# A change to a kernel

A Trainium2 kernel in Tile. Each change is traced through the code before it is run; then its result is given, and at the end why.

## The inputs

The reference program's inputs, by name, type and shape:

~~~text
x: float32 [4096, 256]
adj: int32 [4096, 4096]
L0_gnn_W: float32 [256, 256]
L0_gnn_b_W: float32 [256]
L0_gnn_a_vec: float32 [512]
L0_gnn_b_a: float32 [1]
L1_gnn_W: float32 [256, 256]
L1_gnn_a: float32 [512, 1]
L2_gnn_W: float32 [4, 256, 64]
L2_gnn_a: float32 [4, 128]
L3_gnn_W: float32 [256, 256]
L3_gnn_a: float32 [512, 1]
L3_gnn_wtrans: float32 [512, 256]
~~~

## The kernel

This version passes the check below. Parts that the changes do not touch are left out, as marked.

~~~python
from contextlib import ExitStack
import concourse.bass as bass
import concourse.tile as tile
from concourse import mybir
from concourse.masks import make_identity
from concourse._compat import with_exitstack
F32 = mybir.dt.float32
F16 = mybir.dt.float16
U8 = mybir.dt.uint8
I32 = mybir.dt.int32
AF = mybir.ActivationFunctionType
ALU = mybir.AluOpType
AX = mybir.AxisListType
PSUM = bass.MemoryType.PSUM
P = 128
N = 4096
D = 256
NT = N // P
IB = 512
NIB = N // IB
IT = IB // P
CH = 4
NCH = NT // CH
SLOPE = 0.2
EPS = 1e-5
HEADS, DH = 4, 64
@with_exitstack
def dense_layers(ctx: ExitStack, tc: tile.TileContext, a: dict, out: bass.AP):
    nc = tc.nc
    const = ctx.enter_context(tc.tile_pool(name="const", bufs=1))
    gpool = ctx.enter_context(tc.tile_pool(name="g", bufs=1))
    wpool = ctx.enter_context(tc.tile_pool(name="w", bufs=2))
    prep = ctx.enter_context(tc.tile_pool(name="prep", bufs=1))
    mpool = ctx.enter_context(tc.tile_pool(name="mask", bufs=10))
    work = ctx.enter_context(tc.tile_pool(name="work", bufs=6))
    rows = ctx.enter_context(tc.tile_pool(name="rows", bufs=2))
    small = ctx.enter_context(tc.tile_pool(name="small", bufs=2))
    dram = ctx.enter_context(tc.tile_pool(name="dram", bufs=1, space=bass.MemoryType.DRAM))
    ps_acc = ctx.enter_context(tc.tile_pool(name="ps_acc", bufs=5, space=PSUM))
    ps_tp = ctx.enter_context(tc.tile_pool(name="ps_tp", bufs=1, space=PSUM))
    ps_mm = ctx.enter_context(tc.tile_pool(name="ps_mm", bufs=2, space=PSUM))
    ident = const.tile([P, P], F32, name="ident")
    make_identity(nc, ident)
    ones = const.tile([P, P], F32, name="ones")
    nc.gpsimd.memset(ones, 1.0)
    neghalf = const.tile([P, IT], F32, name="neghalf")
    nc.gpsimd.memset(neghalf, -0.5)
    mask_d = [dram.tile([P, NT, IB], U8, name=f"mask_d{ib}", tag=f"mask_d{ib}") for ib in range(NIB)]
    x_d = [
        [dram.tile([IB, D], F32, name=f"x{l}_d{ib}", tag=f"x{l}_d{ib}") for ib in range(NIB)]
        for l in range(3)
    ]
    def block_rows(ap):
        return ap.rearrange("(c p) d -> p c d", p=P)
    def x_rows(l, ib):
        if l == 0:
            return block_rows(a["x"][ib * IB : (ib + 1) * IB, :])
        return block_rows(x_d[l - 1][ib])
    def load_mask(l, ib, c, stage):
        m = mpool.tile([P, CH, IB], U8, name=f"m_{l}_{ib}_{c}", tag="m")
# ... lines 61 to 63 left out
        raw = stage.tile([P, CH, IB], I32, name=f"raw_{ib}_{c}", tag="raw")
# ... lines 65 to 75 left out
    def weights(l):
        L = Layer()
        L.l = l
        L.heads = (1, 1, HEADS, 2)[l]
        ncols = (D + 2, D + 2, D + 2 * HEADS, 2 * D + 4)[l]
        L.w = wpool.tile([P, 2, ncols], F32, name=f"w{l}", tag="w")
        L.bias = None
        if l == 2:
# ... lines 84 to 88 left out
            wt = prep.tile([DH, HEADS, D], F32, name="wt2", tag="wt")
            nc.sync.dma_start(wt, a["L2_WT"].rearrange("h o i -> o h i"))
            av = prep.tile([DH, HEADS, 2], F32, name="av2", tag="av")
            nc.sync.dma_start(av, a["L2_av"])
            ps = ps_mm.tile([P, 2, 2 * HEADS], F32, name="wa2", tag="mm")
# ... lines 94 to 116 left out
        wt = prep.tile([P, 2, D], F32, name=f"wt{l}", tag="wt")
        nc.sync.dma_start(wt, a[srcT].rearrange("(c p) i -> p c i", p=P))
        av = prep.tile([P, 2, 2], F32, name=f"av{l}", tag="av")
        nc.sync.dma_start(av, a[f"L{l}_av"])
        ps = ps_mm.tile([P, 2, 2], F32, name=f"wa{l}", tag="mm")
# ... lines 122 to 138 left out
        if l == 0:
            L.bias = prep.tile([1, D + 2], F32, name="bias0", tag="bias")
            nc.sync.dma_start(L.bias[:, 0:D], a["L0_bW_row"])
            ba = prep.tile([1, 1], F32, name="ba0", tag="ba")
            nc.sync.dma_start(ba, a["L0_ba"])
            bc = prep.tile([P, 2], F32, name="bc0", tag="bc")
            nc.sync.dma_start(bc, a["L0_bW_col"])
            pb = ps_mm.tile([1, 2], F32, name="pb0", tag="mm")
# ... lines 147 to 153 left out
    def node_tiles(L, gc_pool):
        l, H = L.l, L.heads
        tags = (("ga",), ("gb",), ("ga",), ("gb", "gc"))[l]
        L.g = []
        for tag in tags:
            g = (gc_pool if tag == "gc" else gpool).tile(
                [P, NT, D + 1 if tag == "gc" else D + HEADS], F32, name=f"g{l}_{tag}", tag=tag
            )
            L.g.append(g)
        L.st = small.tile([P, NT, 2 * H], F32, name=f"st{l}", tag="st")
        L.c = small.tile([P, NT, H], F32, name=f"c{l}", tag="c")
        L.hs = small.tile([P, 2, NT], F32, name=f"hs{l}", tag="hs")
    def project(L, ib, xb):
        l, H = L.l, L.heads
        mv = small.tile([P, IT, 2], F32, name=f"mv_{l}_{ib}", tag="mv")
        for it in range(IT):
            st6 = small.tile([P, 6], F32, name=f"st6_{l}_{ib}_{it}", tag="st6")
            nc.vector.bn_stats(st6, xb[:, it, :])
            nc.vector.bn_aggr(mv[:, it, :], st6)
        rstd = small.tile([P, IT], F32, name=f"rstd_{l}_{ib}", tag="rstd")
        nc.vector.tensor_scalar(rstd, mv[:, :, 1], EPS, None, op0=ALU.add)
        nc.gpsimd.tensor_tensor(rstd, rstd, neghalf, op=ALU.pow)
        for it in range(IT):
            jt = ib * IT + it
            z = rows.tile([P, D], F32, name=f"z_{l}_{jt}", tag="z")
            nc.vector.tensor_scalar(
                z, xb[:, it, :], mv[:, it, 0:1], rstd[:, it : it + 1], op0=ALU.subtract, op1=ALU.mult
            )
            nc.vector.scalar_tensor_tensor(z, z, 0.0, z, op0=ALU.is_gt, op1=ALU.mult)
            tp = ps_tp.tile([P, 2, P], F32, name=f"hTp_{l}_{jt}", tag="tp")
            for c in range(2):
                nc.tensor.transpose(tp[:, c, :], z[:, c * P : (c + 1) * P], ident)
            hT = rows.tile([P, 2, P], F32, name=f"hT_{l}_{jt}", tag="hT")
            for c in range(2):
                nc.scalar.activation(
                    hT[:, c, :], tp[:, c, :], AF.Identity, accum_out=L.hs[:, c, jt : jt + 1]
                )
            for k in range(2 if l == 3 else 1):
                n = D if k else D + 2 * H
                ps = ps_mm.tile([P, n], F32, name=f"pj_{l}_{jt}_{k}", tag="mm")
                for c in range(2):
                    nc.tensor.matmul(
                        ps,
                        lhsT=hT[:, c, :],
                        rhs=L.w[:, c, k * (D + 4) : k * (D + 4) + n],
                        start=(c == 0),
                        stop=(c == 1 and L.bias is None),
                    )
                if L.bias is not None:
                    nc.tensor.matmul(ps, lhsT=ones[0:1, :], rhs=L.bias, start=False, stop=True)
                g = L.g[k]
                if k == 0:
                    nc.scalar.copy(L.st[:, jt, :], ps[:, D : D + 2 * H])
                    nc.scalar.activation(L.c[:, jt, :], L.st[:, jt, H : 2 * H], AF.Exp, scale=SLOPE - 1.0)
                if l == 2:
                    nc.scalar.activation(g[:, jt, D : D + H], ps[:, D + H : D + 2 * H], AF.Exp)
                    for h in range(H):
                        cols = slice(h * DH, (h + 1) * DH)
                        nc.scalar.activation(
                            g[:, jt, cols], ps[:, cols], AF.Copy, scale=g[:, jt, D + h : D + h + 1]
                        )
                else:
                    nc.scalar.activation(g[:, jt, D : D + 1], L.st[:, jt, H + k : H + k + 1], AF.Exp)
                    nc.scalar.activation(
                        g[:, jt, 0:D], ps[:, 0:D], AF.Copy, scale=g[:, jt, D : D + 1]
                    )
    def column_sums(L):
        L.sums = []
        hs = small.tile([P, 2, 1], F32, name=f"hsum_{L.l}", tag="hsum", bufs=1)
        nc.vector.tensor_reduce(hs, L.hs, AX.X, ALU.add)
        for k in range(len(L.g)):
            ps = ps_mm.tile([P, D], F32, name=f"cs_{L.l}_{k}", tag="mm")
# ... lines 226 to 233 left out
            s = small.tile([P, D + 1], F32, name=f"sum_{L.l}_{k}", tag=f"sum{k}", bufs=1)
            nc.scalar.copy(s[:, 0:D], ps)
            nc.gpsimd.memset(s[:, D : D + 1], float(N))
            if L.bias is not None:
                pb = ps_mm.tile([P, D], F32, name=f"csb_{L.l}", tag="mm")
# ... lines 239 to 243 left out
    def target_rows(L, ib):
        grow = rows.tile([P, L.heads, IB], F32, name=f"grow_{L.l}_{ib}", tag="grow")
        for h in range(L.heads):
            ps = ps_mm.tile([P, IT, P], F32, name=f"sT_{L.l}_{ib}_{h}", tag="mm")
# ... lines 248 to 256 left out
    def weight(L, jt, h, grow, m):
        p = work.tile([P, IB], F32, name=f"p_{L.l}_{h}_{jt}", tag="p")
        op = ALU.min if L.l == 3 and h == 1 else ALU.max
        nc.vector.scalar_tensor_tensor(
            p, grow[:, h, :], L.c[:, jt, h : h + 1], m[:, jt % CH, :], op0=op, op1=ALU.mult
        )
        return p
    def attend(L, ib, h, grow, masks):
        accs = [
            ps_acc.tile([P, D + 1], F32, name=f"acc_{L.l}_{ib}_{h}_{it}", tag="acc")
            for it in range(IT)
        ]
        for jt in range(NT):
# ... lines 270 to 279 left out
    def attend_heads(L, ib, grow, masks):
        accs = [
            ps_acc.tile([P, IB], F32, name=f"acc_{L.l}_{ib}_{k}", tag="acc") for k in range(3)
        ]
        g = L.g[0]
        for jt in range(NT):
# ... lines 286 to 302 left out
    def elu_add(dst, y, x, name):
        n = rows.tile([P, D], F32, name=f"n_{name}", tag="elu_n", bufs=1)
        nc.vector.tensor_scalar(n, y, 0.0, None, op0=ALU.min)
        e = rows.tile([P, D], F32, name=f"ee_{name}", tag="elu_e", bufs=1)
        nc.scalar.activation(e, n, AF.Exp)
        nc.vector.tensor_sub(y, y, n)
        nc.vector.tensor_add(y, y, x)
        nc.vector.scalar_tensor_tensor(dst, e, -1.0, y, op0=ALU.add, op1=ALU.add)
    def heads_end(L, ib, accs, xb, xn):
        o = rows.tile([P, 3, IB], F32, name=f"o_{ib}", tag="o", bufs=1)
        for k in range(3):
            nc.scalar.copy(o[:, k, :], accs[k])
        for it in range(IT):
            tp = ps_tp.tile([P, 3, P], F32, name=f"oT_{ib}_{it}", tag="tp")
            for k in range(3):
                nc.tensor.transpose(tp[:, k, :], o[:, k, it * P : (it + 1) * P], ident)
            rz = small.tile([P, HEADS], F32, name=f"rz_{ib}_{it}", tag="rz4")
# ... lines 320 to 330 left out
    def attend_end(L, ib, h, accs, xb, xn):
        u = f"{L.l}_{ib}_{h}"
        for it in range(IT):
            acc = accs[it]
            y = rows.tile([P, D + 1], F32, name=f"y_{u}_{it}", tag="y")
            empty = small.tile([P, 1], F32, name=f"empty_{u}_{it}", tag="empty")
            nc.vector.tensor_scalar(empty, acc[:, D : D + 1], 0.0, None, op0=ALU.is_equal)
            nc.vector.scalar_tensor_tensor(y, L.sums[h], empty, acc, op0=ALU.mult, op1=ALU.add)
            rz = small.tile([P, 1], F32, name=f"rz_{u}_{it}", tag="rz")
# ... lines 340 to 353 left out
    def run_layer(L, nxt, stage):
# ... lines 355 to 357 left out
        for ib in range(NIB):
            xb = rows.tile([P, IT, D], F32, name=f"xb_{l}_{ib}", tag="xb")
            nc.sync.dma_start(xb, x_rows(l, ib))
            xn = rows.tile([P, IT, D], F32, name=f"xn_{l}_{ib}", tag="xn", bufs=1)
# ... lines 362 to 372 left out
    def next_layer(l, gc_pool=None):
        L = weights(l)
        node_tiles(L, gc_pool)
        return L
    L0 = next_layer(0)
    for ib in range(NIB):
        xb = rows.tile([P, IT, D], F32, name=f"xb_in_{ib}", tag="xb")
        nc.sync.dma_start(xb, x_rows(0, ib))
        project(L0, ib, xb)
    with tc.tile_pool(name="stage", bufs=2) as stage:
# ... lines 383 to 386 left out
    with tc.tile_pool(name="gc", bufs=1) as gc_pool:
# ... lines 388 to 390 left out
DP = CH
JT = NT - DP
TS0 = IT
DENSE = (4, 2, 1, 1)
ORDER = (None, (0, 4, 1, 5, 2, 6, 3, 7), (0, 4, 5, 6, 7, 2, 1, 3), (0, 2, 3, 4, 5, 6, 7, 1))
LISTED0 = 40
CAPS = (25, 17, 15, 13, 12, 11, 11, 10, 10, 9, 9, 9, 8, 8, 8, 8) + (8,) + (7,) * 7 + (6,) * 8
MAXCAP = max(CAPS[TS0:])
OFFS = [sum(CAPS[TS0:T]) for T in range(NT + 1)]
NLIST = OFFS[NT]
HALF = N // 2
LH = (1, 1, HEADS, 2)
PART = (D + 2, D + 2, DH + 2, D + 2)
GW = tuple(h * p for h, p in zip(LH, PART))
LEAD = (0, 2, 3, 6)
@with_exitstack
def list_layers(ctx: ExitStack, tc: tile.TileContext, a: dict, out: bass.AP, flag):
    nc = tc.nc
    const = ctx.enter_context(tc.tile_pool(name="s_const", bufs=1))
    keep = ctx.enter_context(tc.tile_pool(name="s_keep", bufs=1))
    work = ctx.enter_context(tc.tile_pool(name="s_work", bufs=7))
    rows = ctx.enter_context(tc.tile_pool(name="s_rows", bufs=2))
    small = ctx.enter_context(tc.tile_pool(name="s_small", bufs=4))
    dram = ctx.enter_context(tc.tile_pool(name="s_dram", bufs=1, space=bass.MemoryType.DRAM))
    ps_acc = ctx.enter_context(tc.tile_pool(name="s_acc", bufs=6, space=PSUM))
    ps_mm = ctx.enter_context(tc.tile_pool(name="s_mm", bufs=2, space=PSUM))
    ident = const.tile([P, P], F32, name="s_ident")
    make_identity(nc, ident)
    ones = const.tile([P, P], F32, name="s_ones")
    nc.gpsimd.memset(ones, 1.0)
    eps = const.tile([P, 1], F32, name="s_eps")
    nc.gpsimd.memset(eps, EPS)
    minus = const.tile([P, 1], F32, name="s_minus")
    nc.gpsimd.memset(minus, -1.0)
    nc.scalar.preload_act_table_set("natural_log_exp_and_others")
    onesb = const.tile([P, P], F16, name="s_onesb")
    nc.gpsimd.memset(onesb, 1.0)
    tri = const.tile([P, P], F16, name="s_tri")
# ... lines 429 to 431 left out
    places = const.tile([P, NT - TS0], F32, name="places")
    for T in range(TS0, NT):
        nc.gpsimd.memset(places[:, T - TS0 : T - TS0 + 1], float(P * CAPS[T]))
    x = keep.tile([P, NT, D], F32, name="x")
    mpre = keep.tile([P, DP, N], U8, name="mpre")
    mlist = keep.tile([P, NLIST, P], U8, name="mlist")
    den0 = keep.tile([P, NT], F32, name="den0")
    over = keep.tile([P, NT - TS0], F32, name="over")
    mask_t = [dram.tile([N + 1, IB], U8, name=f"mask_t{b}", tag=f"mask_t{b}") for b in range(NIB)]
    table = [dram.tile([N + 1, GW[l]], F32, name=f"table{l}", tag=f"table{l}") for l in range(4)]
    def table_rows(t, jt):
        r0 = jt // CH * CH * P
        r0 += 1 if r0 >= HALF else 0
        return t[r0 : r0 + CH * P, :].rearrange("(p k) d -> p k d", k=CH)
    class Layer:
        pass
    layers = {}
    def weights(l, pool, prep, q):
        L = layers[l] = Layer()
        L.l = l
        L.H, L.part = LH[l], PART[l]
        ncols = D + 3 * L.H + (D if l == 3 else 0)
        L.w = pool.tile([P, 2, ncols], F32, name=f"s_w{l}", tag=f"s_w{l}")
        L.s = small.tile([P, NT, L.H], F32, name=f"s_s{l}", tag=f"s_s{l % 2}", bufs=1)
        L.ready = [False] * NT
        L.bias = None
        L.table = table[l]
        L.made = False
        L.making = make_weights(L, pool, prep, q)
        return L
    def make_weights(L, pool, prep, q):
        l = L.l
        if l == 2:
# ... lines 465 to 469 left out
            wt = prep.tile([DH, HEADS, D], F32, name="s_wt2", tag="wt")
            q.dma_start(wt, a["L2_WT"].rearrange("h o i -> o h i"))
            av = prep.tile([DH, HEADS, 2], F32, name="s_av2", tag="av")
            q.dma_start(av, a["L2_av"])
            yield 15.0
            ps = ps_mm.tile([P, 2, 2 * HEADS], F32, name="s_wa2", tag="mm")
# ... lines 476 to 504 left out
        wt = prep.tile([P, 2, D], F32, name=f"s_wt{l}", tag="wt")
        q.dma_start(wt, a[srcT].rearrange("(c p) i -> p c i", p=P))
        av = prep.tile([P, 2, 2], F32, name=f"s_av{l}", tag="av")
        q.dma_start(av, a[f"L{l}_av"])
        if l == 0:
            L.bias = prep.tile([1, D + 2], F32, name="s_bias0", tag="s_bias")
            q.dma_start(L.bias[:, 0:D], a["L0_bW_row"])
            ba = prep.tile([1, 1], F32, name="s_ba0", tag="ba")
            q.dma_start(ba, a["L0_ba"])
            bc = prep.tile([P, 2], F32, name="s_bc0", tag="bc")
            q.dma_start(bc, a["L0_bW_col"])
        yield 15.0
        ps = ps_mm.tile([P, 2, 2], F32, name=f"s_wa{l}", tag="mm")
# ... lines 518 to 533 left out
        if l == 0:
            pb = ps_mm.tile([1, 2], F32, name="s_pb0", tag="mm")
# ... lines 536 to 541 left out
            pb = ps_mm.tile([P, D + 2], F32, name="s_pbb", tag="mm")
            nc.tensor.matmul(pb, lhsT=ones[0:1, :], rhs=L.bias, start=True, stop=True)
            L.bias = const.tile([P, D + 3], F32, name="s_bias_all")
# ... lines 545 to 548 left out
        L.made = True
    posts, lists_q = [], []
    clock = [0.0]
    def push(queue, work, delay=0.0):
        queue.append([work, clock[0] + delay])
    def pump(queue, n, width=1, force=False):
        k = 0
        while n and k < min(width, len(queue)):
            if queue[k][1] > clock[0] and not force:
                k += 1
                continue
            n -= 1
            try:
                queue[k][1] = clock[0] + (next(queue[k][0]) or 0.0)
            except StopIteration:
                queue.pop(k)
    def ensure(done):
        while not done():
            assert posts
            pump(posts, 1, force=True)
    stored = [-1] * NT
    def node_rows(L, T0):
        u = f"{L.l}_{T0}"
        tiles = (T0, T0 + 1)
        while any(stored[T] < L.l - 1 for T in tiles) or not L.made:
            yield
        mv = small.tile([P, 2, 2], F32, name=f"s_mv_{u}", tag="mv")
        for k, T in enumerate(tiles):
            st6 = small.tile([P, 6], F32, name=f"s_st6_{u}_{k}", tag="st6")
# ... lines 578 to 580 left out
        r = small.tile([P, 3, 2], F32, name=f"s_r_{u}", tag="r")
# ... lines 582 to 584 left out
        for k, T in enumerate(tiles):
            z = rows.tile([P, D], F32, name=f"s_z_{u}_{k}", tag="z", bufs=4)
# ... lines 587 to 596 left out
        for k, T in enumerate(tiles):
            tp = ps_mm.tile([P, 2, P], F32, name=f"s_tp_{u}_{k}", tag="mm")
            for c in range(2):
                nc.tensor.transpose(tp[:, c, :], zs[k][:, c * P : (c + 1) * P], ident)
            hT = rows.tile([P, 2, P], F32, name=f"s_hT_{u}_{k}", tag="hT")
            nc.scalar.copy(hT, tp)
            hTs.append(hT)
            yield
        yield 1.5
        for k, T in enumerate(tiles):
            g = L.rows(T)
            yield from project(L, T, g, hTs[k], r[:, 2, k : k + 1])
            L.ready[T] = True
            if L.l == 0 and T % CH == CH - 1:
                nc.sync.dma_start(table_rows(L.table, T), L.g[:, T - CH + 1 : T + 1, :])
            elif L.l > 0:
                nc.sync.dma_start(table_rows(L.table, T)[:, T % CH, :], g)
    def rows_of(L, pool):
        def f(T):
            if T < DP:
                return L.pre[:, T, :]
            return pool.tile([P, GW[L.l]], F32, name=f"s_g_{L.l}_{T}", tag="gout", bufs=3)
        return f
    def project(L, T, g, hT, r):
        l, H, n = L.l, L.H, L.part
        u = f"{l}_{T}"
        re = small.tile([P, H], F32, name=f"s_re_{u}", tag=f"re{H}")
        parts = g.rearrange("p (h n) -> p h n", h=H)
        for k in range(2 if l == 3 else 1):
            cols = D if k else D + 3 * H
            ps = ps_mm.tile([P, cols], F32, name=f"s_pj_{u}_{k}", tag="mm")
            for c in range(2):
                nc.tensor.matmul(
                    ps,
                    lhsT=hT[:, c, :],
                    rhs=L.w[:, c, k * (D + 6) : k * (D + 6) + cols],
                    start=(c == 0),
                    stop=(c == 1),
                )
            if k == 0:
                t = ps[:, D + H : D + 3 * H]
                if L.bias is not None:
                    for i in range(2):
                        nc.scalar.activation(
                            g[:, D + i : D + i + 1],
                            t[:, i : i + 1],
                            AF.Exp,
                            scale=r,
                            bias=L.bias[:, D + 1 + i : D + 2 + i],
                        )
                    nc.scalar.activation(
                        L.s[:, T, :], ps[:, D : D + H], AF.Identity, scale=r, bias=L.bias[:, D : D + 1]
                    )
                else:
                    nc.scalar.activation(
                        parts[:, :, n - 2 : n], t.rearrange("p (h k) -> p h k", h=H), AF.Exp, scale=r
                    )
                    nc.scalar.activation(L.s[:, T, :], ps[:, D : D + H], AF.Copy, scale=r)
                nc.scalar.activation(re, parts[:, :, n - 2], AF.Copy, scale=r)
            if l == 2:
                nc.vector.tensor_tensor(
                    parts[:, :, 0:DH],
                    ps[:, 0:D].rearrange("p (h o) -> p h o", h=H),
                    re.unsqueeze(2).to_broadcast([P, H, DH]),
                    op=ALU.mult,
                )
            else:
                nc.scalar.activation(parts[:, k, 0:D], ps[:, 0:D], AF.Copy, scale=re[:, k : k + 1])
            yield
    def list_constants(pool):
        place = pool.tile([P, P, JT // 2], F16, name="place")
# ... lines 668 to 670 left out
        lists = pool.tile([P, MAXCAP, JT * IT], F16, name="lists")
# ... lines 672 to 678 left out
        code = pool.tile([P, JT * IT], F16, name="code")
        n = (NT // 2 - DP) * IT
        for part, tiles, base in ((code[:, 0:n], NT // 2 - DP, DP * P - HALF), (code[:, n:], NT // 2, 1)):
# ... lines 682 to 689 left out
        for k in range(2):
            t = pool.tile([P, NT // 2 + JT, IT], F32, name=f"sums_{k}")
# ... lines 692 to 694 left out
    def list_sources(ib, seen, pool, consts):
# ... lines 696 to 698 left out
        used = pool.tile([P, JT, IT], F16, name=f"used_{ib}", tag="used")
# ... lines 700 to 702 left out
        pre = ps_mm.tile([P, 2, JT, IT], F32, name=f"pre_{ib}", tag="mm")
# ... lines 704 to 710 left out
        pos = pool.tile([P, JT, IT], F32, name=f"pos_{ib}", tag="pos")
# ... lines 712 to 725 left out
        posi = pool.tile([P, JT, IT], I32, name=f"posi_{ib}", tag="posi")
        nc.vector.scalar_tensor_tensor(posi, used, -8192.0, pos, op0=ALU.mult, op1=ALU.add)
        yield
        low = pool.tile([P, 2, JT, IT], I32, name=f"low_{ib}", tag="low")
        nc.vector.tensor_scalar(low[:, 0], posi, P - 1, None, op0=ALU.bitwise_and)
        nc.vector.tensor_scalar(low[:, 1], posi, 7, None, op0=ALU.logical_shift_right)
        lof = pool.tile([P, IT, JT], F16, name=f"lof_{ib}", tag="lof")
        nc.vector.tensor_copy(lof, low[:, 0].rearrange("p j t -> p t j"))
        hib = pool.tile([P, n], F16, name=f"hib_{ib}", tag="hib")
        nc.vector.tensor_copy(hib, low[:, 1].rearrange("p j t -> p (j t)"))
        yield
        val = pool.tile([P, MAXCAP, n], F16, name=f"val_{ib}", tag="val")
# ... lines 738 to 743 left out
        for t in range(IT):
            T = ib * IT + t
            cap = CAPS[T]
            ps = None
            for j in range(JT):
                if j % half == 0:
                    first = pool.tile([P, P, half], F16, name=f"first_{T}_{j}", tag="first")
# ... lines 751 to 757 left out
                if ps is None:
                    ps = ps_mm.tile([P, MAXCAP], F32, name=f"idx_ps_{T}", tag="mm")
# ... lines 760 to 768 left out
            idx = keep.tile([P, cap], I32, name=f"idx_{T}", tag=f"idx_{T}")
            nc.vector.tensor_scalar(idx, ps[:, 0:cap], float(HALF), None, op0=ALU.add)
            index[T] = idx
            yield
    index = {}
    masks_of = [
        (T, k)
        for b0, b1 in ((DENSE[0], NIB), (1, DENSE[0]))
        for T in range(b0 * IT, b1 * IT)
        for k in range(CAPS[T])
    ]
    def gather_masks(n, tile=None):
        for T, k in list(masks_of):
            if n and T in index and tile in (None, T):
                nc.gpsimd.indirect_dma_start(
                    out=mlist[:, OFFS[T] + k, :],
                    out_offset=None,
                    in_=mask_t[T // IT],
                    in_offset=bass.IndirectOffsetOnAxis(ap=index[T][:, k : k + 1], axis=0),
                    element_offset=T % IT * P,
                )
                masks_of.remove((T, k))
                n -= 1
    def find_flag():
        bad = small.tile([P, 4], F32, name="bad", tag="bad", bufs=1)
        nc.vector.tensor_reduce(bad[:, 0:1], over, AX.X, ALU.max)
        nc.vector.tensor_reduce(bad[:, 1:2], den0, AX.X, ALU.min)
        nc.vector.tensor_scalar(bad[:, 2:4], bad[:, 0:2], 0.0, None, op0=ALU.is_gt)
        nc.vector.tensor_scalar(bad[:, 3:4], bad[:, 3:4], -1.0, 1.0, op0=ALU.mult, op1=ALU.add)
        nc.vector.tensor_add(bad[:, 2:3], bad[:, 2:3], bad[:, 3:4])
        yield
        ps = ps_mm.tile([1, 1], F32, name="bad_ps", tag="mm")
        nc.tensor.matmul(ps, lhsT=bad[:, 2:3], rhs=ones[:, 0:1], start=True, stop=True)
        yield
        nc.vector.tensor_scalar(flag, ps, 0.0, None, op0=ALU.is_gt)
    def target_rows(L, T0, nt, big, nact):
        w = nt * P
        grow = (L.big if big else L.pool).tile(
            [P, L.H, w], F32, name=f"s_grow_{L.l}_{T0}", tag=big or "grow", bufs=None if big == "growb" else 2
        )
        per = max(1, 512 // w)
        for h0 in range(0, L.H, per):
            hs = range(h0, min(L.H, h0 + per))
            ps = ps_mm.tile([P, len(hs), nt, P], F32, name=f"s_sT_{L.l}_{T0}_{h0}", tag="mm")
# ... lines 813 to 827 left out
    class Unit:
        def __init__(u, L, T0, nt, n, get, big=None, heads=None, like=None, cost=1.7, nact=0, rates=(2, 0, 0), per=1):
            u.L, u.T0, u.nt, u.n, u.get, u.big = L, T0, nt, n, get, big
            u.heads = list(range(L.H) if heads is None else heads)
            u.like, u.cost, u.nact, u.rates = like, cost, nact, rates
            u.per = per
            u.on_end = None
            u.grow = u.accs = None
            u.steps = {}
        def plan(u):
            return [(u, i) for i in range(u.n)]
        def is_ready(u):
            return all(u.L.ready[u.T0 : u.T0 + u.nt])
        def prepare(u):
            if u.grow is None and u.like:
                u.like.prepare()
                u.grow = u.like.grow
            if u.grow is None:
                ensure(u.is_ready)
                u.grow = target_rows(u.L, u.T0, u.nt, u.big, u.nact)
        def fetch(u, i):
            u.prepare()
            u.steps[i] = u.get(i)
        def begin(u, i):
            if u.nact:
                heads, g, m = u.steps[i]
                w = work.tile([P, u.L.H, P], F32, name=f"s_p_{u.L.l}_{u.T0}_{i}", tag="p")
                n = u.L.part
                for h in range(u.L.H - u.nact, u.L.H):
                    nc.scalar.activation(
                        w[:, h, :], u.grow[:, h, :], AF.Relu, scale=g[h][:, n - 1 : n], bias=minus
                    )
                u.steps[i] += (w,)
        def weigh(u, i):
# ... lines 862 to 865 left out
            else:
                p = work.tile([P, len(heads), w], F32, name=f"s_p_{L.l}_{u.T0}_{i}_{heads[0]}", tag="p")
# ... lines 868 to 887 left out
        def multiply(u, i):
# ... lines 889 to 893 left out
            else:
                if first:
                    u.accs = [
                        {
                            h: ps_acc.tile([P, n], F32, name=f"s_acc_{L.l}_{u.T0 + it}_{h}", tag="acc")
# ... lines 899 to 913 left out
        def multiply_heads(u, heads, g, p, first, last):
            w = u.nt * P
            if first and u.nt == 1:
                t = ps_acc.tile([DH + 1, HEADS, w], F32, name=f"s_accm_2_{u.T0}", tag="acc")
                u.accs = [t]
                u.regions = [t[:, h, :] for h in range(HEADS)]
            elif first:
                if heads[0] == 0:
                    u.accs = []
                t = ps_acc.tile([DH + 1, w], F32, name=f"s_accm_2_{u.T0}_{heads[0]}", tag="acc")
# ... lines 924 to 934 left out
        def end(u):
            l = u.L.l
            for it in range(u.nt):
                T = u.T0 + it
# ... lines 939 to 947 left out
    def end0(T, acc):
        acc = acc[0]
        nc.vector.tensor_copy(den0[:, T : T + 1], acc[:, D : D + 1])
        rz = small.tile([P, 1], F32, name=f"s_rz_0_{T}", tag="rz")
        nc.vector.reciprocal(rz, den0[:, T : T + 1])
        nc.vector.scalar_tensor_tensor(
            x[:, T, :], acc[:, 0:D], rz, x[:, T, :], op0=ALU.mult, op1=ALU.add
        )
        stored[T] = 0
    def elu_add(dst, y, scale, T, u):
        e = layers[1].big.tile([P, D], F32, name=f"s_e_{u}", tag="elu_e", bufs=2)
        r = layers[1].big.tile([P, D], F32, name=f"s_er_{u}", tag="elu_r", bufs=2)
        nc.scalar.activation(e, y, AF.Exp, scale=scale)
        nc.scalar.activation(r, y, AF.Relu, scale=scale)
        yield 1.5
        nc.vector.scalar_tensor_tensor(r, e, 1.0, r, op0=ALU.min, op1=ALU.add)
        nc.vector.scalar_tensor_tensor(dst, r, -1.0, x[:, T, :], op0=ALU.add, op1=ALU.add)
    def end1(T, acc):
        acc = acc[0]
        rz = small.tile([P, 1], F32, name=f"s_rz_1_{T}", tag="rz")
        nc.vector.reciprocal(rz, acc[:, D : D + 1])
        yield from elu_add(x[:, T, :], acc[:, 0:D], rz, T, f"1_{T}")
        stored[T] = 1
    def end2(u, it, T):
        big = layers[2].big
        o = big.tile([DH + 1, HEADS, P], F32, name=f"s_o_{T}", tag="o", bufs=2)
# ... lines 974 to 979 left out
        tp = ps_mm.tile([P, HEADS, DH + 1], F32, name=f"s_oT_{T}", tag="mm")
# ... lines 981 to 985 left out
        rz = small.tile([P, HEADS], F32, name=f"s_rz_2_{T}", tag="rz4")
        nc.vector.reciprocal(rz, tp[:, :, DH])
        y = big.tile([P, HEADS, DH], F32, name=f"s_y2_{T}", tag="y2", bufs=2)
# ... lines 989 to 994 left out
    def end3(T, acc):
        big = layers[3].big
        rz = small.tile([P, 2], F32, name=f"s_rz_3_{T}_{len(acc)}", tag="rz2")
        if 0 in acc:
            y = firsts[T] = big.tile(
# ... lines 1000 to 1003 left out
        if 1 in acc:
# ... lines 1005 to 1009 left out
            o = big.tile([P, D], F32, name=f"s_out_{T}", tag="out", bufs=2)
            yield from elu_add(o, y, -1.0, T, f"3_{T}")
            nc.sync.dma_start(out[T * P : (T + 1) * P, :], o)
    def run(plan):
        n = len(plan)
        for p in range(n + LEAD[3]):
            if p + 4 < n and plan[p + 4][1] == 0 and plan[p + 4][0].is_ready():
                plan[p + 4][0].prepare()
            for lead, stage in zip(LEAD, (Unit.fetch, Unit.begin, Unit.weigh, Unit.multiply)):
                if 0 <= p - lead < n:
                    stage(*plan[p - lead])
            if p >= LEAD[3]:
                u = plan[p - LEAD[3]][0]
                clock[0] += u.cost
                pump(posts, u.rates[0], width=2)
                pump(lists_q, u.rates[1])
                gather_masks(u.rates[2])
    def listed_sources(L, T, pool):
        heads = list(range(L.H))
        def get(i):
            if i < DP:
                g = L.g[:, i, :] if L.l == 0 else L.pre[:, i, :]
                m = mpre[:, i, T * P : (T + 1) * P]
            else:
                ensure(lambda: all(L.ready))
                while T not in index:
                    pump(lists_q, 1, force=True)
                gather_masks(CAPS[T], T)
                k = i - DP
                g = pool.tile([P, GW[L.l]], F32, name=f"s_gg_{L.l}_{T}_{k}", tag="gg")
                nc.gpsimd.indirect_dma_start(
                    out=g,
                    out_offset=None,
                    in_=L.table,
                    in_offset=bass.IndirectOffsetOnAxis(ap=index[T][:, k : k + 1], axis=0),
                )
                m = mlist[:, OFFS[T] + k, :]
            return heads, [g[:, h * L.part : (h + 1) * L.part] for h in heads], m
        return get
    with ExitStack() as phase:
        prep = phase.enter_context(tc.tile_pool(name="s_prep", bufs=1))
        lists_p = phase.enter_context(tc.tile_pool(name="s_lists", bufs=1))
        stage = phase.enter_context(tc.tile_pool(name="s_stage", bufs=4))
        mpool = phase.enter_context(tc.tile_pool(name="s_mask", bufs=5))
        gpool = phase.enter_context(tc.tile_pool(name="s_g0", bufs=1))
        big0 = phase.enter_context(tc.tile_pool(name="s_big0", bufs=2))
        gat0 = phase.enter_context(tc.tile_pool(name="s_gather0", bufs=7))
        def load_x(b):
            nc.sync.dma_start(
                x[:, b * IT : (b + 1) * IT, :],
                a["x"][b * IB : (b + 1) * IB, :].rearrange("(c p) d -> p c d", p=P),
            )
            for T in (b * IT, b * IT + 2):
                push(posts, node_rows(L0, T))
        def zero_rows():
            zero = prep.tile([1, 2 * D], F32, name="zero", tag="wt")
            nc.gpsimd.memset(zero, 0.0)
            for b in range(NIB):
                nc.sync.dma_start(mask_t[b][HALF : HALF + 1, :], zero[:, 0 : IB // 4].bitcast(U8))
            for l in range(4):
                for k in range(0, GW[l], D + 2):
                    n = min(D + 2, GW[l] - k)
                    nc.sync.dma_start(table[l][HALF : HALF + 1, k : k + n], zero[:, 0:n])
        L0 = weights(0, prep, prep, nc.scalar)
        next(L0.making)
        L0.g = gpool.tile([P, NT, GW[0]], F32, name="g0")
        L0.rows = lambda T: L0.g[:, T, :]
        L0.big, L0.pool = big0, rows
        half = CH // 2
        dense_steps = DENSE[0] * NT
        sides = [2 + 3 * k for k in range((NIB - DENSE[0]) * NCH)]
        order = []
# ... lines 1082 to 1087 left out
        def load():
            n = len(loaded)
            if n == len(order):
                return
            ib, c = order[n]
            loaded[order[n]] = []
            for h in range(2):
                raw = stage.tile([P, half, IB], I32, name=f"s_raw_{ib}_{c}_{h}", tag="raw")
                r0 = (c * CH + h * half) * P
                nc.sync.dma_start(
                    raw,
                    a["adjT"][r0 : r0 + half * P, ib * IB : (ib + 1) * IB].rearrange(
                        "(c p) i -> p c i", p=P
                    ),
                )
                loaded[ib, c].append(raw)
        def mask_chunk(ib, c):
            load()
            if ib == 0:
                behind(c)
            m = (
                mpre[:, :, ib * IB : (ib + 1) * IB]
                if c == 0
                else mpool.tile([P, CH, IB], U8, name=f"s_m_{ib}_{c}", tag="m")
            )
            for h, raw in enumerate(loaded[ib, c]):
                nc.vector.tensor_scalar(m[:, h * half : (h + 1) * half, :], raw, 0.0, None, op0=ALU.is_gt)
            if c > 0:
                nc.sync.dma_start(table_rows(mask_t[ib], c * CH), m)
            if ib > 0:
                if c == 0:
                    seen[ib] = lists_p.tile([P, JT, IT], F32, name=f"seen_{ib}", tag="seen", bufs=4)
                else:
                    nc.vector.tensor_reduce(
                        seen[ib][:, (c - 1) * CH : c * CH, :].rearrange("p j t -> p (j t)"),
                        m.rearrange("p j i -> p (j i)")
                        .bitcast(I32)
                        .rearrange("p (t w) -> p t w", w=P // 4),
                        AX.X,
                        ALU.max,
                    )
                if c == NCH - 1:
                    push(lists_q, list_sources(ib, seen[ib], lists_p, consts))
            return m
        def behind(c):
            if c + 4 < NIB:
                load_x(c + 4)
            if c == 4:
                zero_rows()
            if c == 5:
                L1 = weights(1, const, prep, nc.sync)
                L1.pre = keep.tile([P, DP, GW[1]], F32, name="pre1")
                L1.rows = rows_of(L1, rows)
                L1.pool = rows
                next(L1.making)
                push(posts, L1.making, 15.0)
        def block(ib):
            masks = {}
            def get(jt):
                if jt % CH == 0:
                    masks[jt // CH] = mask_chunk(ib, jt // CH)
                for k, at in enumerate(sides):
                    if at == ib * NT + jt:
                        mask_chunk(DENSE[0] + k // NCH, k % NCH)
                ensure(lambda: L0.ready[jt])
                return [0], [L0.g[:, jt, :]], masks[jt // CH][:, jt % CH, :]
            return Unit(L0, ib * IT, IT, NT, get, big="growb", rates=(2, 2, 2))
        load_x(0)
# ... lines 1156 to 1159 left out
        for _ in L0.making:
            pass
        plan, listed = [], []
        for T in range(DENSE[0] * IT, NT):
            u = Unit(L0, T, 1, DP + CAPS[T], listed_sources(L0, T, gat0), cost=0.45, rates=(1, 2, 0))
            listed += u.plan()
        for ib in range(DENSE[0]):
            for step in block(ib).plan():
                plan.append(step)
                if ib * NT + step[1] >= LISTED0:
                    n = 1 + step[1] % 2
# ... lines 1171 to 1177 left out
    late = ctx.enter_context(tc.tile_pool(name="s_late", bufs=1))
    gat = ctx.enter_context(tc.tile_pool(name="s_gather", bufs=9))
    stream = ctx.enter_context(tc.tile_pool(name="s_stream", bufs=3))
    for l in (2, 3):
        L = weights(l, late, late, nc.sync)
        L.pre = late.tile([P, DP, GW[l]], F32, name=f"pre{l}")
        L.rows = rows_of(L, late)
        L.pool = late
    def late_weights():
        for l in (2, 3):
            yield from layers[l].making
# ... lines 1189 to 1192 left out
    for l in (1, 2, 3):
        L = layers[l]
        def all_sources(L, T0, nt, heads, per):
# ... lines 1196 to 1199 left out
            def get(i):
                jt, k = divmod(i, per)
                jt = ORDER[L.l][jt // CH] * CH + jt % CH
                mine = heads[k : k + 1] if per > 1 else heads
                if jt < DP:
                    ensure(lambda: L.ready[jt])
                    return mine, [L.pre[:, jt, h * n : (h + 1) * n] for h in mine], mpre[:, jt, w]
                if jt % CH == 0 and k == 0:
                    ensure(lambda: all(L.ready[jt : jt + CH]))
                    gt = stream.tile(
                        [P, CH, n * len(heads)], F32, name=f"s_gs_{L.l}_{T0}_{jt}_{heads[0]}", tag="gs"
                    )
                    nc.sync.dma_start(gt, table_rows(L.table, jt)[:, :, cols])
                    mt = stream.tile([P, CH, nt * P], U8, name=f"s_ms_{L.l}_{T0}_{jt}_{heads[0]}", tag="ms")
                    nc.sync.dma_start(mt, table_rows(mask_t[T0 // IT], jt)[:, :, 0 : nt * P])
                    held["t"] = gt, mt
                gt, mt = held["t"]
                h0 = heads[0]
                return (
                    mine,
                    [gt[:, jt % CH, (h - h0) * n : (h - h0 + 1) * n] for h in mine],
                    mt[:, jt % CH, :],
                )
# ... lines 1223 to 1227 left out
        else:
            per = L.H
            first = []
            for ib in range(DENSE[l]):
                first += Unit(
# ... lines 1233 to 1237 left out
                    big="o" if ib else "growb",
                    cost=0.9 if l == 2 else 1.7,
                    per=per,
                    rates=(2, 0, 1 if l == 1 else 0),
                ).plan()
        tiles = []
        tail = DENSE[0] if l == 1 else DENSE[1]
        for T in (*range(tail * IT, NT), *range(DENSE[l] * IT, tail * IT)):
# ... lines 1246 to 1259 left out
def gat_layers(tc: tile.TileContext, a: dict, out: bass.AP):
    nc = tc.nc
    with tc.tile_pool(name="flag", bufs=1) as pool:
        flag = pool.tile([1, 1], I32, name="flag")
        with tc.manual_schedule(engines={mybir.EngineType.Pool}):
            list_layers(tc, a, out, flag)
        again = nc.values_load(flag[0:1, 0:1], min_val=0, max_val=1)
        with tc.If(again > 0):
            dense_layers(tc, a, out)
def kernel(**inputs):
# ... lines 1270 to 1273 left out
    def a_columns(x):
        return x.reshape(2, 2, P).transpose(2, 1, 0)
# ... lines 1276 to 1296 left out
    for name, x in laid.items():
        x = np.ascontiguousarray(x)
        arrays[f"in_{name}"] = x
        args[name] = nc.dram_tensor(
            f"in_{name}", x.shape, mybir.dt.from_np(x.dtype), kind="ExternalInput"
        ).ap()
    out = nc.dram_tensor("out_0", (N, D), F32, kind="ExternalOutput").ap()
# ... lines 1304 to 1307 left out
~~~

## The check

Each version is built for the chip and then run in the instruction-level simulator with its race detector on. The run must end, and the outputs must be finite and agree with the reference within bounds. A version can fail by a data race, a semaphore race, a deadlock, NaN or inf, wrong values, a read of memory that it has not written, or a refusal by the build. The simulator fills memory that was never written with NaN and refuses most reads of bytes that still belong to an earlier tile. Tile gives a tile its slot at its first write; tiles of one tag take their slots in the order in which the code first writes them, while other ready work may be reordered; a deadlock over slots is found when the kernel is built. The race detector takes semaphore waits and drains, with what follows from them, as order. Queue order serves between TensorE's matmuls and transposes, except in the row-tile case below; on another engine it does not order a compute instruction's write after an earlier compute instruction's read, whatever the distance. It also counts as data races, when nothing orders them, two engines on one PSUM bank and 32-partition quadrant, reads included; two matmuls from different row tiles of one tiling mode into one bank and quadrant; and two Pool instructions in which different Q7 cores both read or both write the same 16 partitions, the cores being counted from each operand's start partition. A wait on an engine's compute instruction covers its earlier compute instructions. Most reads of SBUF or PSUM bytes last written under another tensor's name are refused, padding included.

## Change 1, to the kernel above

~~~diff
--- before.py
+++ after.py
@@ -393,7 +393,7 @@
 TS0 = IT
 DENSE = (4, 2, 1, 1)
 ORDER = (None, (0, 4, 1, 5, 2, 6, 3, 7), (0, 4, 5, 6, 7, 2, 1, 3), (0, 2, 3, 4, 5, 6, 7, 1))
-LISTED0 = 40
+LISTED0 = 48
 CAPS = (25, 17, 15, 13, 12, 11, 11, 10, 10, 9, 9, 9, 8, 8, 8, 8) + (8,) + (7,) * 7 + (6,) * 8
 MAXCAP = max(CAPS[TS0:])
 OFFS = [sum(CAPS[TS0:T]) for T in range(NT + 1)]
@@ -402,6 +402,11 @@
 LH = (1, 1, HEADS, 2)
 PART = (D + 2, D + 2, DH + 2, D + 2)
 GW = tuple(h * p for h, p in zip(LH, PART))
+MW = IB // 4
+MASKS_IN = {1: (2, False), 2: (1, False), 3: (1, True), 4: (0, False), 5: (0, True), 6: (4, False), 7: (4, True)}
+LAYER = (0, 1, 2, 3, 0)
+FRONT = tuple(MW * ((l, False) in MASKS_IN.values()) for l in range(5))
+TW = tuple(FRONT[l] + GW[LAYER[l]] + MW * ((l, True) in MASKS_IN.values()) for l in range(5))
 LEAD = (0, 2, 3, 6)
 @with_exitstack
 def list_layers(ctx: ExitStack, tc: tile.TileContext, a: dict, out: bass.AP, flag):
@@ -437,12 +442,20 @@
     mlist = keep.tile([P, NLIST, P], U8, name="mlist")
     den0 = keep.tile([P, NT], F32, name="den0")
     over = keep.tile([P, NT - TS0], F32, name="over")
-    mask_t = [dram.tile([N + 1, IB], U8, name=f"mask_t{b}", tag=f"mask_t{b}") for b in range(NIB)]
-    table = [dram.tile([N + 1, GW[l]], F32, name=f"table{l}", tag=f"table{l}") for l in range(4)]
+    table = [dram.tile([N + 1, TW[l]], F32, name=f"table{l}", tag=f"table{l}") for l in range(5)]
+    mask_t = dram.tile([N + 1, IB], U8, name="mask_t")
     def table_rows(t, jt):
         r0 = jt // CH * CH * P
         r0 += 1 if r0 >= HALF else 0
         return t[r0 : r0 + CH * P, :].rearrange("(p k) d -> p k d", k=CH)
+    def feature_rows(l, jt):
+        return table_rows(table[l], jt)[:, :, FRONT[l] : FRONT[l] + GW[LAYER[l]]]
+    def mask_rows(b, jt):
+        if b == 0:
+            return table_rows(mask_t, jt)
+        l, behind = MASKS_IN[b]
+        c0 = FRONT[l] + GW[LAYER[l]] if behind else 0
+        return table_rows(table[l], jt)[:, :, c0 : c0 + MW].bitcast(U8)
     class Layer:
         pass
     layers = {}
@@ -455,7 +468,6 @@
         L.s = small.tile([P, NT, L.H], F32, name=f"s_s{l}", tag=f"s_s{l % 2}", bufs=1)
         L.ready = [False] * NT
         L.bias = None
-        L.table = table[l]
         L.made = False
         L.making = make_weights(L, pool, prep, q)
         return L
@@ -598,7 +610,7 @@
             tp = ps_mm.tile([P, 2, P], F32, name=f"s_tp_{u}_{k}", tag="mm")
             for c in range(2):
                 nc.tensor.transpose(tp[:, c, :], zs[k][:, c * P : (c + 1) * P], ident)
-            hT = rows.tile([P, 2, P], F32, name=f"s_hT_{u}_{k}", tag="hT")
+            hT = rows.tile([P, 2, P], F32, name=f"s_hT_{u}_{k}", tag="hT", bufs=3)
             nc.scalar.copy(hT, tp)
             hTs.append(hT)
             yield
@@ -608,9 +620,9 @@
             yield from project(L, T, g, hTs[k], r[:, 2, k : k + 1])
             L.ready[T] = True
             if L.l == 0 and T % CH == CH - 1:
-                nc.sync.dma_start(table_rows(L.table, T), L.g[:, T - CH + 1 : T + 1, :])
+                nc.sync.dma_start(feature_rows(L.l, T), L.g[:, T - CH + 1 : T + 1, :])
             elif L.l > 0:
-                nc.sync.dma_start(table_rows(L.table, T)[:, T % CH, :], g)
+                nc.sync.dma_start(feature_rows(L.l, T)[:, T % CH, :], g)
     def rows_of(L, pool):
         def f(T):
             if T < DP:
@@ -771,24 +783,6 @@
             index[T] = idx
             yield
     index = {}
-    masks_of = [
-        (T, k)
-        for b0, b1 in ((DENSE[0], NIB), (1, DENSE[0]))
-        for T in range(b0 * IT, b1 * IT)
-        for k in range(CAPS[T])
-    ]
-    def gather_masks(n, tile=None):
-        for T, k in list(masks_of):
-            if n and T in index and tile in (None, T):
-                nc.gpsimd.indirect_dma_start(
-                    out=mlist[:, OFFS[T] + k, :],
-                    out_offset=None,
-                    in_=mask_t[T // IT],
-                    in_offset=bass.IndirectOffsetOnAxis(ap=index[T][:, k : k + 1], axis=0),
-                    element_offset=T % IT * P,
-                )
-                masks_of.remove((T, k))
-                n -= 1
     def find_flag():
         bad = small.tile([P, 4], F32, name="bad", tag="bad", bufs=1)
         nc.vector.tensor_reduce(bad[:, 0:1], over, AX.X, ALU.max)
@@ -826,7 +820,7 @@
                     )
         return grow
     class Unit:
-        def __init__(u, L, T0, nt, n, get, big=None, heads=None, like=None, cost=1.7, nact=0, rates=(2, 0, 0), per=1):
+        def __init__(u, L, T0, nt, n, get, big=None, heads=None, like=None, cost=1.7, nact=0, rates=(2, 0), per=1):
             u.L, u.T0, u.nt, u.n, u.get, u.big = L, T0, nt, n, get, big
             u.heads = list(range(L.H) if heads is None else heads)
             u.like, u.cost, u.nact, u.rates = like, cost, nact, rates
@@ -1023,7 +1017,6 @@
                 clock[0] += u.cost
                 pump(posts, u.rates[0], width=2)
                 pump(lists_q, u.rates[1])
-                gather_masks(u.rates[2])
     def listed_sources(L, T, pool):
         heads = list(range(L.H))
         def get(i):
@@ -1034,16 +1027,26 @@
                 ensure(lambda: all(L.ready))
                 while T not in index:
                     pump(lists_q, 1, force=True)
-                gather_masks(CAPS[T], T)
                 k = i - DP
-                g = pool.tile([P, GW[L.l]], F32, name=f"s_gg_{L.l}_{T}_{k}", tag="gg")
+                at, behind = MASKS_IN[T // IT]
+                own = LAYER[at] == L.l
+                at = at if own else L.l
+                more = 0 if not own else (T % IT + 1 if behind else IT - T % IT) * MW // IT
+                wide = pool.tile([P, GW[L.l] + more], F32, name=f"s_gg_{L.l}_{T}_{k}", tag="gg")
+                front = 0 if behind else more
                 nc.gpsimd.indirect_dma_start(
-                    out=g,
+                    out=wide,
                     out_offset=None,
-                    in_=L.table,
+                    in_=table[at],
                     in_offset=bass.IndirectOffsetOnAxis(ap=index[T][:, k : k + 1], axis=0),
-                )
+                    element_offset=FRONT[at] - front,
+                )
+                g = wide[:, front : front + GW[L.l]]
                 m = mlist[:, OFFS[T] + k, :]
+                if own:
+                    c0 = (GW[L.l] + more) * 4 - P if behind else 0
+                    kept, m = m, wide.bitcast(U8)[:, c0 : c0 + P]
+                    nc.scalar.copy(kept, m)
             return heads, [g[:, h * L.part : (h + 1) * L.part] for h in heads], m
         return get
     with ExitStack() as phase:
@@ -1053,7 +1056,7 @@
         mpool = phase.enter_context(tc.tile_pool(name="s_mask", bufs=5))
         gpool = phase.enter_context(tc.tile_pool(name="s_g0", bufs=1))
         big0 = phase.enter_context(tc.tile_pool(name="s_big0", bufs=2))
-        gat0 = phase.enter_context(tc.tile_pool(name="s_gather0", bufs=7))
+        gat0 = phase.enter_context(tc.tile_pool(name="s_gather0", bufs=6))
         def load_x(b):
             nc.sync.dma_start(
                 x[:, b * IT : (b + 1) * IT, :],
@@ -1064,11 +1067,9 @@
         def zero_rows():
             zero = prep.tile([1, 2 * D], F32, name="zero", tag="wt")
             nc.gpsimd.memset(zero, 0.0)
-            for b in range(NIB):
-                nc.sync.dma_start(mask_t[b][HALF : HALF + 1, :], zero[:, 0 : IB // 4].bitcast(U8))
-            for l in range(4):
-                for k in range(0, GW[l], D + 2):
-                    n = min(D + 2, GW[l] - k)
+            for l in range(5):
+                for k in range(0, TW[l], D + 2):
+                    n = min(D + 2, TW[l] - k)
                     nc.sync.dma_start(table[l][HALF : HALF + 1, k : k + n], zero[:, 0:n])
         L0 = weights(0, prep, prep, nc.scalar)
         next(L0.making)
@@ -1077,7 +1078,7 @@
         L0.big, L0.pool = big0, rows
         half = CH // 2
         dense_steps = DENSE[0] * NT
-        sides = [2 + 3 * k for k in range((NIB - DENSE[0]) * NCH)]
+        sides = [2 + 3 * k - k // 8 for k in range((NIB - DENSE[0]) * NCH)]
         order = []
         for s in range(dense_steps):
             if s % CH == 0:
@@ -1112,8 +1113,11 @@
             )
             for h, raw in enumerate(loaded[ib, c]):
                 nc.vector.tensor_scalar(m[:, h * half : (h + 1) * half, :], raw, 0.0, None, op0=ALU.is_gt)
-            if c > 0:
-                nc.sync.dma_start(table_rows(mask_t[ib], c * CH), m)
+            if c > 0 or ib in MASKS_IN:
+                nc.sync.dma_start(mask_rows(ib, c * CH), m)
+            if ib == 6:
+                ensure(lambda: all(L0.ready[c * CH : (c + 1) * CH]))
+                nc.sync.dma_start(feature_rows(4, c * CH), L0.g[:, c * CH : (c + 1) * CH, :])
             if ib > 0:
                 if c == 0:
                     seen[ib] = lists_p.tile([P, JT, IT], F32, name=f"seen_{ib}", tag="seen", bufs=4)
@@ -1151,7 +1155,7 @@
                         mask_chunk(DENSE[0] + k // NCH, k % NCH)
                 ensure(lambda: L0.ready[jt])
                 return [0], [L0.g[:, jt, :]], masks[jt // CH][:, jt % CH, :]
-            return Unit(L0, ib * IT, IT, NT, get, big="growb", rates=(2, 2, 2))
+            return Unit(L0, ib * IT, IT, NT, get, big="growb", rates=(2, 2))
         load_x(0)
         load()
         for b in range(1, 4):
@@ -1161,13 +1165,13 @@
             pass
         plan, listed = [], []
         for T in range(DENSE[0] * IT, NT):
-            u = Unit(L0, T, 1, DP + CAPS[T], listed_sources(L0, T, gat0), cost=0.45, rates=(1, 2, 0))
+            u = Unit(L0, T, 1, DP + CAPS[T], listed_sources(L0, T, gat0), cost=0.45, rates=(1, 2))
             listed += u.plan()
         for ib in range(DENSE[0]):
             for step in block(ib).plan():
                 plan.append(step)
                 if ib * NT + step[1] >= LISTED0:
-                    n = 1 + step[1] % 2
+                    n = 2
                     plan += listed[:n]
                     del listed[:n]
         run(plan + listed)
@@ -1209,9 +1213,9 @@
                     gt = stream.tile(
                         [P, CH, n * len(heads)], F32, name=f"s_gs_{L.l}_{T0}_{jt}_{heads[0]}", tag="gs"
                     )
-                    nc.sync.dma_start(gt, table_rows(L.table, jt)[:, :, cols])
+                    nc.sync.dma_start(gt, feature_rows(L.l, jt)[:, :, cols])
                     mt = stream.tile([P, CH, nt * P], U8, name=f"s_ms_{L.l}_{T0}_{jt}_{heads[0]}", tag="ms")
-                    nc.sync.dma_start(mt, table_rows(mask_t[T0 // IT], jt)[:, :, 0 : nt * P])
+                    nc.sync.dma_start(mt, mask_rows(T0 // IT, jt)[:, :, 0 : nt * P])
                     held["t"] = gt, mt
                 gt, mt = held["t"]
                 h0 = heads[0]
@@ -1238,7 +1242,6 @@
                     big="o" if ib else "growb",
                     cost=0.9 if l == 2 else 1.7,
                     per=per,
-                    rates=(2, 0, 1 if l == 1 else 0),
                 ).plan()
         tiles = []
         tail = DENSE[0] if l == 1 else DENSE[1]
~~~

### Trace

1. The hunks, in order.
- `LISTED0` 40→48: where layer-0 list steps begin among the dense steps.
- New `MW`, `MASKS_IN`, `LAYER`, `FRONT`, `TW`: column layout of the DRAM tables.
- `mask_t` becomes one tensor (block 0 only). `table` has five entries of width `TW[l]`. `feature_rows` and `mask_rows` are new and `L.table` goes.
- Tag `hT` gets `bufs=3`.
- Feature stores go through `feature_rows`.
- `masks_of`, `gather_masks` and the third rate go.
- `listed_sources`: a `wide` tile (tag `gg`) carries features plus mask, and `nc.scalar.copy` keeps the mask in `mlist`.
- `s_gather0` bufs 7→6.
- `zero_rows` covers five tables.
- `sides` is tightened by `k // 8`.
- `mask_chunk` stores c=0 too, and copies layer-0 features to table 4 when ib is 6.
- Two listed steps follow each dense step.
- Streamed loads use the new helpers.

2. Layout arithmetic. `MW` = 512/4 = 128 floats, one 512-byte mask row. The pairs with False are l = 2, 1, 0, 4, so `FRONT` = (128, 128, 128, 0, 128). `GW` = (258, 258, 264, 516). `TW`: l=0, 1 and 4 give 128+258+128 = 514; l=2 gives 128+264 = 392; l=3 gives 516. Feature and mask columns are disjoint.

3. Does the gather address the right bytes? Take T=16 (ib 4, `(0, False)`, t=0): `more` = 4·32 = 128, `front` = 128, `element_offset` = 128−128 = 0, width 386. The mask is bytes 0..127, columns 0..31, which is tile 0 of the block. T=18: `more` = 64, offset 64, first 32 floats are mask columns 64..95, tile 2. T=31 (ib 7, `(4, True)`, t=3): `more` = 128, offset 128, columns 128..513, exactly the row end at 514. `c0` = 386·4−128 = 1416, the last 128 bytes of 1544. T=20 (behind, t=0): width 290, `c0` = 1032, directly behind the 258 features. Features start at `front` in every case. In-bounds and correct.

4. When a block belongs to another layer, `at = L.l`, `more` = 0, offset `FRONT[L.l]` (128, 128 or 0), width `GW`. This is a plain feature gather, and `m` is the `mlist` slice. Who wrote that slice? Blocks 4–7 are own in layer 0, whose listed T are 16..31. Blocks 2 and 3 are own in layer 1, whose listed T are 16..31, then 8..15. Block 1 is own in layer 2, whose T run 8..31, then 4..7. Layer 3 owns none and finds all 28 tiles kept. Every copy is issued in `fetch`, before a later layer passes `ensure(lambda: all(L.ready))` for its own gathers. All k in 0..CAPS[T]−1 are copied. No NaN read from `mlist`.

5. Are all gathered table bytes written? Row HALF: `range(0, TW[l], D + 2)` gives pieces 258+256, 258+134 or 258+258; `zero` is 512 wide and memset. Other rows: `table_rows` skips row HALF, and `if c > 0 or ib in MASKS_IN` writes every chunk of blocks 1–7. Block 0 omits c=0 in `mask_t`, but streamed sources take `jt < DP` from `mpre`, and no listed tile has T<4. So the unzeroed HALF row of `mask_t` is never read. Table 4 features come from the `ib == 6` branch, all eight chunks.

6. Timing of those stores. `sides` = 2+3k−k//8: ib 4 ends at k=7, step 23; ib 5 at k=15, 46; ib 6 at k=23, 69; ib 7 at k=31, 2+93−3 = 92. All entries remain distinct (k=15→46, k=16→48). Lists begin after dense step 48. T=16's first gather is listed step 4, after dense step 50; table 0's last mask is step 46. T=24 is preceded by 12+7·11 = 89 steps, so its first gather is index 93, after dense step 94; table 4 is complete at 92. T=28 starts at 129, first gather 133, dense step 114. So data precede each gather in the code, and Tile turns that order into waits.

7. Can `while T not in index: pump(lists_q, 1, force=True)` spin on an empty queue? The block's list generator is pushed at c=7, steps 23, 46, 69, 92, before needs at 50, 72, 94, 114. It is always queued first. `ensure` for ib 6 at step 48 is already met, since dense block 0 required every `L0.ready[jt]` by step 31. How `order` is filled is left out, but it is built from `dense_steps` in the same region.

8. Do six `gg` slots with lead 6 deadlock, Pool being in manual order? Gather k in one unit needs the tile of gather k−6. Caps for T=16..31 are 8, seven 7s, eight 6s. Only k=6 or 7 reuses within a unit, and those units are interleaved two per dense step, so six list steps are eight or nine plan positions apart. `multiply` for the old tile is traced at +6, before the new gather. The tail: 80 dense steps take 160 of 64+105 = 169 listed steps, leaving nine, all of T=31 with cap 6; its slots come from T=30, ten positions back. The added ACT copy depends only on its own gather. No cycle.

9. Legality. `nc.scalar.copy(kept, m)` is U8 SBUF to U8 SBUF; values 0 and 1 survive it, and the Trainium skill allows a 1-byte operand to start anywhere. ScalarE may write SBUF. Mask bytes viewed as F32 only pass through F32-to-F32 DMA, which does not cast, so Pool's queue and bits are sound. `mask_rows` bitcasts a unit-step last dimension, 128 floats to 512 bytes, matching `m` [P, 4, 512]. `mask_rows(...)[:, :, 0 : nt * P]` slices in bytes.

10. Are there races on the double roles? Copy (ScalarE) and weigh (VectorE) both read `wide`; these two SBUF readers do not conflict. `mlist` is written once per slice. The Trainium skill says DMAs are not ordered by their queue; here Tile's tracked table writes and gather reads supply semaphores. Table 2's mask reads in layer 1 and later feature stores use disjoint columns.

11. Space. `gg` in phase 0, each tile padded to 32 bytes: 7·1056 = 7392 bytes becomes 6·1568 = 9408, plus 2016; `hT` adds 1024. Later, `gg`'s widest remains 516 floats (392 at most for own tiles). Growth is about 3 KiB; no total is formed here. This remains the one unclosed risk. Left-out lines could also name a removed function; nothing printed does.

12. Forecast. The riskiest access is the combined gather with its mask slice; `element_offset=FRONT[at] - front` and `c0` place it correctly, and step 6 shows the table complete beforehand. Nothing found fails; SBUF room is the leading doubt. The version is expected to pass.

Verdict before the run: it passes the check (chance of passing: 80 in 100).

### Result

The version passed the check. It also gave the right result on a Trainium2 chip.

## Why change 1 passed

A near version deadlocked:

~~~text
DeadlockException: Deadlock detected!
Tile s_hT_1_14_0_5435 (needed by I-5436, InstTensorCopy from kernel.py::614) is waiting for a slot of tag 'hT' of pool 's_rows' (bufs=2); all of that tag's slots are held by s_hT_1_12_0_5413, s_hT_1_12_1_5421.
Tile s_pj_1_12_0_5451 (needed by I-5452, InstMatmult from kernel.py::641) is waiting for a slot of tag 'mm' of pool 's_mm' (bufs=2); all of that tag's slots are held by s_tp_1_14_0_5432, s_tp_1_14_1_5438.
Tile s_wt3_5694 (needed by I-5695, InstDMACopy from kernel.py::518) is waiting for a slot of tag 'wt' of pool 's_late' (bufs=1); all of that tag's slots are held by s_wt2_5581.
[cut]
~~~

From that version to this one:

~~~diff
--- before.py
+++ after.py
@@ -611,5 +611,5 @@
             for c in range(2):
                 nc.tensor.transpose(tp[:, c, :], zs[k][:, c * P : (c + 1) * P], ident)
-            hT = rows.tile([P, 2, P], F32, name=f"s_hT_{u}_{k}", tag="hT")
+            hT = rows.tile([P, 2, P], F32, name=f"s_hT_{u}_{k}", tag="hT", bufs=3)
             nc.scalar.copy(hT, tp)
             hTs.append(hT)
@@ -1057,5 +1057,5 @@
         gpool = phase.enter_context(tc.tile_pool(name="s_g0", bufs=1))
         big0 = phase.enter_context(tc.tile_pool(name="s_big0", bufs=2))
-        gat0 = phase.enter_context(tc.tile_pool(name="s_gather0", bufs=7))
+        gat0 = phase.enter_context(tc.tile_pool(name="s_gather0", bufs=6))
         def load_x(b):
             nc.sync.dma_start(
@@ -1079,5 +1079,5 @@
         half = CH // 2
         dense_steps = DENSE[0] * NT
-        sides = [2 + 3 * k for k in range((NIB - DENSE[0]) * NCH)]
+        sides = [2 + 3 * k - k // 8 for k in range((NIB - DENSE[0]) * NCH)]
         order = []
         for s in range(dense_steps):
@@ -1114,5 +1114,5 @@
             for h, raw in enumerate(loaded[ib, c]):
                 nc.vector.tensor_scalar(m[:, h * half : (h + 1) * half, :], raw, 0.0, None, op0=ALU.is_gt)
-            if c > 0:
+            if c > 0 or ib in MASKS_IN:
                 nc.sync.dma_start(mask_rows(ib, c * CH), m)
             if ib == 6:
~~~

The version holds where node rows of two tile pairs interleave. `pump(posts, u.rates[0], width=2)` can advance the pair at 14 between the transposes and the projections of the pair at 12.

The near version shows the result with two `hT` slots. `I-5436`, the copy into `s_hT_1_14_0_5435`, waits for a slot held by `s_hT_1_12_0_5413` or `s_hT_1_12_1_5421`. The first is released only after the matmuls of `s_pj_1_12_0_5451`, whose `I-5452` waits for an `mm` slot. Both `mm` slots are held by `s_tp_1_14_0_5432` and `s_tp_1_14_1_5438`, and the first is freed only by `I-5436`. The wait of `s_wt3_5694` is likely downstream; the message is cut.

`tag="hT", bufs=3` breaks the cycle. The copy takes a third slot and frees `s_tp_1_14_0`; the projection takes that `mm` slot, and its matmuls release `s_hT_1_12_0` for the next copy. The rule, from the message and the code: a slot returns only after its tile's last access, here a read, and where no other slot of the tag can come free, that reader must not need a slot held behind the waiter.

The first kernel also had two `hT` slots; likely its pump order (`LISTED0` 40, fewer list steps per dense step) kept the pairs apart, not run.

The trace in hindsight. The forecast was right, but no step tested `hT`, the real risk; steps 3 to 7 close the gather's addresses and timing correctly.
Step 8: "eight or nine plan positions apart" is false: six list steps span three periods of one dense and two listed, always nine. "ten positions back" is false: `T=31`'s six gathers lie 13, 12, 12, 11, 11 and 10 positions after the `T=30` gathers whose slots they take. Its conclusion for `gg` stands.
Step 11: "the one unclosed risk" is false: the `hT` and `mm` slots were another.
The pass settles the space doubt of step 11 and the left-out `order` on which step 7 leaned.

To carry over. When a change alters how often interleaved generators are pumped, follow each pair of slot tags (here `hT` and `mm`) through two generators at once: check that a copy waiting for one tag does not hold the other tag's slot that the release needs.
